# A change to a kernel

A Trainium2 kernel in raw Bass. Each change is traced through the code before it is run; then its result is given, and at the end why.

## The inputs

From the reference program:

~~~python
kernel_name = 'mk_xattn_ffn_d4_seqx_r8_385ab8'
~~~

The reference program's inputs, by name, type and shape:

~~~text
x: float32 [4, 512, 128]
ctx_1024: float32 [4, 32, 128]
mask_BxSxS2_ik1: int32 [4, 512, 32]
mask_BxS2_bk0: bool [4, 32]
L0_xattn_Wq: float32 [128, 128]
L0_xattn_bq: float32 [128]
L0_xattn_Wk: float32 [128, 128]
L0_xattn_bk: float32 [128]
L0_xattn_Wv: float32 [128, 128]
L0_xattn_bv: float32 [128]
L0_xattn_Wo: float32 [128, 128]
L0_xattn_bo: float32 [128]
L0_ffn_w_router: float32 [8, 128]
L0_ffn_w_gate: float32 [256, 128]
L0_ffn_w_down: float32 [8, 128, 256]
L1_xattn_Wq: float32 [128, 128]
L1_xattn_bq: float32 [128]
L1_xattn_Wk: float32 [128, 128]
L1_xattn_bk: float32 [128]
L1_xattn_Wv: float32 [128, 128]
L1_xattn_bv: float32 [128]
L1_ffn_Wg: float32 [128, 8]
L1_ffn_Ws1: float32 [128, 256]
L1_ffn_Ws3: float32 [128, 256]
L1_ffn_Ws2: float32 [256, 128]
L1_ffn_We1: float32 [8, 128, 256]
L1_ffn_We3: float32 [8, 128, 256]
L1_ffn_We2: float32 [8, 256, 128]
L2_xattn_q_w: float32 [128, 128]
L2_xattn_q_b: float32 [128]
L2_xattn_kv_w: float32 [128, 256]
L2_xattn_kv_b: float32 [256]
L2_xattn_proj_w: float32 [128, 128]
L2_xattn_proj_b: float32 [128]
L2_ffn_ln1_g: float32 [128]
L2_ffn_ln1_b: float32 [128]
L2_ffn_w1: float32 [512, 128]
L2_ffn_b1: float32 [512]
L2_ffn_ln2_g: float32 [512]
L2_ffn_ln2_b: float32 [512]
L2_ffn_w2: float32 [128, 512]
L2_ffn_b2: float32 [128]
L3_xattn_w_q: float32 [128, 128]
L3_xattn_b_q: float32 [128]
L3_xattn_w_k: float32 [128, 128]
L3_xattn_b_k: float32 [128]
L3_xattn_w_v: float32 [128, 128]
L3_xattn_b_v: float32 [128]
L3_xattn_w_o: float32 [128, 128]
L3_xattn_b_o: float32 [128]
L3_ffn_Wg: float32 [128, 12]
L3_ffn_Wup: float32 [12, 128, 512]
L3_ffn_bup: float32 [12, 512]
L3_ffn_Wdown: float32 [12, 512, 128]
L3_ffn_bdown: float32 [12, 128]
~~~

## The kernel

This version passes the check below. Parts that the changes do not touch are left out, as marked.

~~~python
import concourse.bass as bass
import numpy as np
from concourse import mybir
from contextlib import ExitStack
F32 = mybir.dt.float32
F16 = mybir.dt.float16
BF16 = mybir.dt.bfloat16
I32 = mybir.dt.int32
U32 = mybir.dt.uint32
U8 = mybir.dt.uint8
ALU = mybir.AluOpType
ACT = mybir.ActivationFunctionType
AX = mybir.AxisListType.X
P = 128
BATCHES, SEQ, KEYS = 4, 512, 32
TILES = SEQ // P
NTILES = BATCHES * TILES
HEADS, DEPTH = 16, 8
QUADS = 4
VCOLS = 36
E0, E1, E3 = 8, 8, 12
S1 = E1 + 1
AT_LAST = 2
CAPACITY = -(-BATCHES * SEQ * 5 // (E0 * 4))
WSCALE = 64.0
EPS = 1e-5
MAGIC = float(0x5F3759DF)
W_GATE = 0
W_DOWN0 = W_GATE + 256
W_1 = W_DOWN0 + 2 * E0 * P
W_3 = W_1 + S1 * 256
W_2 = W_3 + S1 * 256
W_UP = W_2 + S1 * 256
# ... lines 34 to 54 left out
class Chain:
    def __init__(self, eng, sem, per, rnd):
        self.eng, self.sem, self.per, self.rnd, self.at = eng, sem, per, rnd, 0
    def then(self, ins, between=None):
        self.at += 1
        ins.then_inc(self.sem, 1)
        if between:
            between()
        self.eng.wait_ge(self.sem, self.rnd * self.per + self.at)
    def done(self):
        assert self.at == self.per, (self.at, self.per)
# ... lines 66 to 69 left out
def build(nc, x, ctx, attw, cols, rows, biases, router, moe_w, mlp_w, bdown, mask1, mask2, consts, out):
    stack = ExitStack()
    with stack:
# ... lines 73 to 78 left out
        X = sb("X", [P, NTILES, P])
# ... lines 80 to 114 left out
        big = sb("big", [P, 2, 4, SEQ])
        sub = [big[:, 0, j, :].rearrange("p (h k) -> p h k", k=KEYS) for j in range(2)]
        prob = [big[:, 0, 2 + j, :] for j in range(2)]
        probT = [big[:, 1, j, :].rearrange("p (c t) -> p c t", t=P) for j in range(2)]
        hh = sb("hh", [P, 2, 4, SEQ], F16)
        hl = sb("hl", [P, 2, 4, SEQ], F16)
# ... lines 121 to 137 left out
        gsum = sb("gsum", [P, TILES])
        gden = sb("gden", [P, TILES])
        gmax = sb("gmax", [P, TILES])
        mask16 = sb("mask16", [P, TILES, E0], F16)
        before = sb("before", [P, TILES + 1, E0], F16)
        cw = sb("cw", [P, TILES, 12])
        acc = o
        bias32 = big[0:1, 1, 2:4, :].rearrange("p a b -> p (a b)")
        inv1 = mx[:, 0, 0:TILES]
        allow, penal, s1a, s1b = (big[:, 1, 2, i * P:(i + 1) * P].rearrange("p (t k) -> p t k", k=KEYS)
# ... lines 148 to 151 left out
        pb = [stack.enter_context(nc.psum_tensor(f"pb{i}", [P, 512], F32)) for i in range(8)]
        hl_f = [hl[:, j, 0:2, :].bitcast(F32).rearrange("p a b -> p (a b)").rearrange("p (c t) -> p c t", t=P)
# ... lines 154 to 158 left out
        shared = ("ln", "xn", "xT_mm", "xT", "q_mm", "q", "scores", "subbed", "exped", "pT_mm", "pT", "av",
# ... lines 160 to 164 left out
        common = ("ln", "xn", "xT_mm", "xT", "xh", "xl", "route_mm", "diff", "gexp", "dve", "cw", "up", "act", "hh",
                  "split", "down", "acc", "x")
        own = {0: ("masks", "count_mm"), 1: ("prod",), 3: ("cwT_mm", "cwT", "bias_mm", "bias")}
        F = {l: sems(f"f{l}", *common, *own[l]) for l in (0, 1, 3)}
        M = sems("m", "ln", "xn", "ln2", "xn2", "xT_mm", "xT", "up", "gelu", "dve", "n", "nT_mm", "nT", "down", "x")
        block = stack.enter_context(nc.Block())
        XADD = {"a0": (A[0]["x"], 1, 0), "f0": (F[0]["x"], 1, 0), "a1": (A[1]["x"], 1, 0), "f1": (F[1]["x"], 1, 0),
                "a2": (A[2]["x"], 1, ROUND0[2]), "f2": (M["x"], 1, 0), "a3": (A[3]["x"], 1, ROUND0[3]),
                "f3": (F[3]["x"], 1, 0)}
        SET = {"a0": (A[0], 0), "f0": (F[0], 0), "a1": (A[1], 0), "f1": (F[1], 0), "a2": (A[2], ROUND0[2]),
               "f2": (M, 0), "a3": (A[3], ROUND0[3]), "f3": (F[3], 0)}
        NEXT = {"a0": "f0", "f0": "a1", "a1": "f1", "f1": "a2", "a2": "f2", "f2": "a3", "a3": "f3", "f3": None}
        def following(stage, b, more):
            return (stage, b + 1) if more else (NEXT[stage], 0)
        ORDER = ["a0", "f0", "a1", "f1", "a2", "f2", "a3", "f3"]
        def stage_wait(eng, stage, b):
            n = ORDER.index(stage)
            if n == 0:
                eng.wait_ge(ld["x"], 16)
            else:
                s, k, done = XADD[ORDER[n - 1]]
                eng.wait_ge(s, (b + 1) * k + done)
# ... lines 187 to 192 stand in the diff
            sp.dma_start(col[:, :], cols).then_inc(ld["small"], 16)
            sp.dma_start(kc[:, :], consts).then_inc(ld["const"], 16)
            sp.dma_start(X[:, :, :], x.rearrange("(t p) d -> p t d", p=P)).then_inc(ld["x"], 16)
            sp.dma_start(aw[:, :, :], attw).then_inc(ld["att"], 16)
            sp.dma_start(row[:, :], rows.to_broadcast([P, R_COLS])).then_inc(ld["small"], 16)
# ... lines 198 to 214 left out
        def _(pool):
# ... lines 216 to 223 left out
            def keys_apart(l):
                pool.wait_ge(pre["kT"], 4)
                for b in range(BATCHES):
                    ins = nc.gpsimd.tensor_tensor(kbd[l][:, b, :, :], bcast(kT[:, l, b, :], 1, HEADS),
                                                  bcast(headm, 2, KEYS), ALU.mult)
# ... lines 229 to 231 left out
            def cut(n, at):
                dst = bass.ds((2 * at + n) * PIECE, PIECE)
                factor = scale64[:, :].to_broadcast([P, PIECE])
                pool.wait_ge(ld_w[n], 16 * (at + 1))
                nc.gpsimd.tensor_tensor(scaled[n][:, :], raw[n][:, :], factor, ALU.mult)
                nc.gpsimd.tensor_tensor(WH[:, dst], raw[n][:, :], factor, ALU.mult)
                pool.drain()
                nc.gpsimd.tensor_tensor(WL[:, dst], scaled[n][:, :], WH[:, dst], ALU.subtract)\
                    .then_inc(w["raw_used"], 1)
            with pool.Fori(0, PIECES // 2) as i:
                cut(0, i)
# ... lines 243 to 248 stand in the diff
            act.wait_ge(ld["small"], 80)
            for n, l in enumerate((0, 1, 2, 3)):
                act.wait_ge(pre["kT_mm"], n + 1)
                A_(kT[:, l, :, :], pb[n % 2][:, 0:P].rearrange("p (b k) -> p b k", k=KEYS), ACT.Identity,
                   bias=col[:, C_BK[l]:C_BK[l] + 1]).then_inc(pre["kT"], 1)
            def turned(stage, b):
                if stage in (None, "f2"):
                    return
                s, r0 = SET[stage]
                act.wait_ge(s["xT_mm"], (b + r0) + 1)
                A_(xnT[:, :], pb[6][:, :], ACT.Copy).then_inc(s["xT"], 1)
                if stage[0] == "f":
                    A_(xh[:, b, :], pb[6][:, :], ACT.Copy).then_inc(s["xh"], 1)
            def query(stage, b):
                if stage is not None and stage[0] == "a":
                    s, r0 = SET[stage]
                    l = int(stage[1])
                    act.wait_ge(s["q_mm"], (b + r0) + 1)
                    A_(qT[:, :], pb[6][:, :], ACT.Identity, bias=col[:, C_BQ[l]:C_BQ[l] + 1]).then_inc(s["q"], 1)
            def heads(l):
# ... lines 269 to 280 left out
                def body(b, left):
                    after = following(f"a{l}", b, left > 0)
                    copy(b, 0)
                    ex(b, 2)
                    copy(b, 1)
                    turned(*after)
                    ex(b, 3)
                    copy(b, 2)
                    query(*after)
                    copy(b, 3)
                    if left:
                        ex(b + 1, 0)
                    act.wait_ge(s["oT_mm"], (b + r0) + 1)
                    A_(oT[:, :], pb[7][:, :], ACT.Copy).then_inc(s["oT"], 1)
                    if left:
                        ex(b + 1, 1)
                    elif l != 2:
                        route_exp(l, 0)
                if l == 0:
                    turned("a0", 0)
                    query("a0", 0)
                ex(0, 0)
                ex(0, 1)
                with act.Fori(0, BATCHES - 2) as b:
                    body(b, 2)
                body(BATCHES - 2, 1)
# ... lines 307 to 324 stand in the diff
                    act.wait_ge(s["route_mm"], b + 1)
                    A_(gexp[:, :, 0:E1], pb[6][:, 0:TILES * E1].rearrange("p (t e) -> p t e", e=E1), ACT.Exp,
                       scale=-1.0).then_inc(s["gexp"], 1)
                else:
# ... lines 329 to 331 left out
            def moe0():
                s = F[0]
                def hidden(b, first=False):
                    for c in range(2):
                        act.wait_ge(s["up"], 2 * b + c + 1)
                        A_(big[:, 0, c, :], pb[c][:, :], ACT.Silu, scale=1.0 / WSCALE).then_inc(s["act"], 1)
                    act.wait_ge(s["act"], 2 * b + 2)
                    if not first:
                        act.wait_ge(s["down"], TILES * b)
                    A_(hh[:, 0, 0:2, :], big[:, 0, 0:2, :], ACT.Copy).then_inc(s["hh"], 1)
                def body(b, more):
                    turned(*following("f0", b, more))
                    query(*following("f0", b, more))
                    if more:
                        route_exp(0, b + 1)
                        hidden(b + 1)
                hidden(0, first=True)
                with act.Fori(0, BATCHES - 1) as b:
                    body(b, True)
                body(BATCHES - 1, False)
            def moe1():
                s = F[1]
                def hidden(b, e, j, at=0):
                    g = S1 * b + e
                    for c in range(2):
                        act.wait_ge(s["up"], 4 * g + 2 * c + 1)
                        A_(big[:, j, at + c, :], pb[c][:, :], ACT.Silu, scale=1.0 / WSCALE).then_inc(s["act"], 1)
                    for c in range(2):
                        act.wait_ge(s["prod"], 2 * g + c + 1)
                        A_(hh[:, j, at + c, :], big[:, j, at + c, :], ACT.Copy).then_inc(s["hh"], 1)
                def pair(b, p, at=0):
                    hidden(b, 2 * p + 1, 1)
                    hidden(b, 2 * p + 2, 0, at)
                def body(b, more):
                    with act.Fori(0, 2) as p:
                        pair(b, p)
                    turned(*following("f1", b, more))
                    pair(b, 2)
                    query(*following("f1", b, more))
                    if more:
                        route_exp(1, b + 1)
                    pair(b, 3, AT_LAST)
                    if more:
                        hidden(b + 1, 0, 0)
                hidden(0, 0, 0)
                with act.Fori(0, BATCHES - 1) as b:
                    body(b, True)
                body(BATCHES - 1, False)
            def moe3():
                s = F[3]
                def hidden(b, e, j):
                    g = E3 * b + e
                    for c in range(4):
                        act.wait_ge(s["up"], 4 * g + c + 1)
                        A_(big[:, j, c, :], pb[c][:, :], ACT.Gelu, scale=1.0 / WSCALE,
                           bias=col[:, bass.ds(C_BUP + 4 * e + c, 1)]).then_inc(s["act"], 1)
                        if c >= 2:
                            act.wait_ge(s["act"], 4 * g + 2 * c - 2)
                            A_(hh[:, j, 2 * c - 4:2 * c - 2, :], big[:, j, 2 * c - 4:2 * c - 2, :], ACT.Copy)\
                                .then_inc(s["hh"], 1)
# ... lines 392 to 397 left out
                def body(b, more):
                    with act.Fori(0, 2) as p:
                        pair(b, p)
                    if more:
                        turned("f3", b + 1)
                    with act.Fori(2, 4) as p:
                        pair(b, p)
                    if more:
                        route_exp(3, b + 1)
                    pair(b, 4)
                    hidden(b, E3 - 1, 1)
                    if more:
                        copy_cwT(b + 1)
                        hidden(b + 1, 0, 0)
# ... lines 412 to 416 left out
            def mlp():
                s = M
                def prep(b):
                    act.wait_ge(s["xT_mm"], b + 1)
                    A_(xnT[:, :], pb[6][:, :], ACT.Identity, scale=col[:, C_G1:C_G1 + 1],
                       bias=col[:, C_B1:C_B1 + 1]).then_inc(s["xT"], 1)
                def gelu(b, t, first=False):
# ... lines 424 to 426 left out
                    A_(big[:, 1, t, :], pb[t][:, :], ACT.Gelu).then_inc(s["gelu"], 1)
                def affine(b, t):
                    act.wait_ge(s["nT_mm"], TILES * b + t + 1)
                    if t >= 2:
                        act.wait_ge(s["down"], TILES * b + t - 1)
# ... lines 432 to 435 left out
                def body(b, left):
                    if left == 0:
                        query("a3", 0)
                    if left:
                        for t in range(TILES):
                            gelu(b + 1, t)
                    for t in range(TILES):
                        affine(b, t)
                    if left > 1:
                        prep(b + 2)
                    elif left:
                        turned("a3", 0)
# ... lines 448 to 460 left out
        def _(pe):
            mm = nc.tensor.matmul
            def pairs(dst, stat, mov, start, stop):
                (sh, sl), (mh, ml) = stat, mov
                mm(dst, sh, mh, start=start, stop=False)
                mm(dst, sl, mh, start=False, stop=False)
                return mm(dst, sh, ml, start=False, stop=stop)
# ... lines 468 to 496 left out
            def first_product(stage, b):
# ... lines 498 to 505 left out
                n, at = ((E0, 0), (E1, E0), None, (E3, E0 + E1))[l]
# ... lines 507 to 511 left out
            def heads(l):
# ... lines 513 to 556 left out
                def body(b, left):
                    after = following(f"a{l}", b, left > 0)
                    turn(b, 0)
                    scores(b, 2)
                    turn(b, 1)
                    values(b, 0)
                    turn_normal(*after)
                    scores(b, 3)
                    turn(b, 2)
                    values(b, 1)
                    first_product(*after)
                    turn(b, 3)
                    values(b, 2)
                    if left:
                        scores_next(b + 1, 0)
                    values(b, 3)
                    if left:
                        scores_next(b + 1, 1)
                    turn_values(b)
                    pe.wait_ge(s["oT"], (b + r0) + 1)
                    project(b)
# ... lines 578 to 590 left out
            def single():
                s = A[1]
                def body(b, more):
                    pe.wait_ge(s["q"], b + 1)
                    for t in range(TILES):
                        ins = mm(pb[0][:, t * KEYS:(t + 1) * KEYS], qT[:, t * P:(t + 1) * P],
                                 kT[:, 1, b, :], start=True, stop=True)
                    ins.then_inc(s["scores"], 1)
                    turn_normal(*following("a1", b, more))
                    pe.wait_ge(s["exped"], b + 1)
                    for t in range(TILES):
                        ins = nc.tensor.transpose(pb[1][0:KEYS, t * P:(t + 1) * P], s1a[:, t, :], ident)
                    ins.then_inc(s["pT_mm"], 1)
                    first_product(*following("a1", b, more))
                    pe.wait_ge(s["pT"], b + 1)
                    for t in range(TILES):
                        ins = mm(pb[4][:, t * P:(t + 1) * P], p1T[:, t * P:(t + 1) * P], v1[:, b, :],
                                 start=True, stop=True)
                    ins.then_inc(s["av"], 1)
                with pe.Fori(0, BATCHES - 1) as b:
                    body(b, True)
                body(BATCHES - 1, False)
            def moe0():
# ... lines 614 to 623 left out
                def up(b):
                    pe.wait_ge(s["xl"], b + 1)
                    for c in range(2):
                        pairs(pb[c][:, :], gate_w[c], (xh[:, b, :], xl[:, b, :]), True, True).then_inc(s["up"], 1)
                def down(b, t):
                    if t == 0:
                        pe.wait_ge(s["split"], b + 1)
                    if t >= 2:
                        pe.wait_ge(s["acc"], E0 * (TILES * b + t - 1))
                    for n in range(2):
                        for c in range(2):
                            at = W_DOWN0 + c * E0 * P + n * 512
                            tok = slice(t * P, (t + 1) * P)
                            ins = pairs(pb[2 + 2 * (t % 2) + n][:, :], (hh[:, 0, c, tok], hl[:, 0, c, tok]),
                                        (WH[:, at:at + 512], WL[:, at:at + 512]), c == 0, c == 1)
                    ins.then_inc(s["down"], 1)
                def body(b, more):
                    down(b, 0)
                    down(b, 1)
                    turn_normal(*following("f0", b, more))
                    down(b, 2)
                    first_product(*following("f0", b, more))
                    if more:
                        up(b + 1)
                    down(b, 3)
                    if more:
                        count(b + 1)
# ... lines 651 to 655 left out
                with pe.Fori(0, BATCHES - 1) as b:
                    body(b, True)
                body(BATCHES - 1, False)
            def wpair(at, n=P):
                return WH[:, bass.ds(at, n)], WL[:, bass.ds(at, n)]
            def moe1():
                s = F[1]
                def up(b, e, guard=True):
                    g = S1 * b + e
                    for c in range(2):
                        for i, base in enumerate((W_1, W_3)):
                            if guard and i:
                                pe.wait_ge(s["prod"], 2 * g + c - 1)
                            elif guard:
                                pe.wait_ge(s["act"], 2 * g + c - 1)
                            pairs(pb[2 * i + c][:, :], wpair(base + e * 256 + c * P),
                                  (xh[:, b, :], xl[:, b, :]), True, True).then_inc(s["up"], 1)
                def down(b, e, j, at=0):
                    pe.wait_ge(s["split"], S1 * b + e + 1)
                    for t in range(TILES):
                        tok = slice(t * P, (t + 1) * P)
                        for c in range(2):
                            ins = pairs(pb[4 + j][:, tok], (hh[:, j, at + c, tok], hl[:, j, at + c, tok]),
                                        wpair(W_2 + e * 256 + c * P), c == 0, c == 1)
                    ins.then_inc(s["down"], 1)
                def pair(b, p):
                    up(b, 2 * p + 1)
                    down(b, 2 * p, 0)
                    up(b, 2 * p + 2)
                    down(b, 2 * p + 1, 1)
                def body(b, more):
                    with pe.Fori(0, 2) as p:
                        pair(b, p)
                    turn_normal(*following("f1", b, more))
                    pair(b, 2)
                    first_product(*following("f1", b, more))
                    pair(b, 3)
                    if more:
                        pe.wait_ge(s["xl"], b + 2)
                        up(b + 1, 0)
                    down(b, S1 - 1, 0, AT_LAST)
                pe.wait_ge(w["raw_used"], PIECES_L1)
                pe.wait_ge(s["xl"], 1)
                up(0, 0, guard=False)
                with pe.Fori(0, BATCHES - 1) as b:
                    body(b, True)
                body(BATCHES - 1, False)
            def moe3():
                s = F[3]
                def up(b, e, guard=True):
                    g = E3 * b + e
                    for c in range(4):
                        if guard:
                            pe.wait_ge(s["act"], 4 * g - 3 + c)
                        pairs(pb[c][:, :], wpair(W_UP + e * 512 + c * P),
                              (xh[:, b, :], xl[:, b, :]), True, True).then_inc(s["up"], 1)
                def down(b, e, j):
                    pe.wait_ge(s["split"], E3 * b + e + 1)
                    for t in range(TILES):
                        tok = slice(t * P, (t + 1) * P)
                        for c in range(4):
                            ins = pairs(pb[4 + j][:, tok], (hh[:, j, c, tok], hl[:, j, c, tok]),
                                        wpair(W_DOWN3 + e * 512 + c * P), c == 0, c == 3)
                    ins.then_inc(s["down"], 1)
# ... lines 720 to 730 left out
                def pair(b, p):
                    up(b, 2 * p + 1)
                    down(b, 2 * p, 0)
                    up(b, 2 * p + 2)
                    down(b, 2 * p + 1, 1)
                def body(b, more):
                    with pe.Fori(0, 2) as p:
                        pair(b, p)
                    if more:
                        turn_normal("f3", b + 1)
                    pair(b, 2)
                    if more:
                        first_product("f3", b + 1)
                    with pe.Fori(3, 5) as p:
                        pair(b, p)
                    up(b, E3 - 1)
                    if more:
                        turn_weights(b + 1)
                    down(b, E3 - 2, 0)
                    if more:
                        bias(b + 1)
                        up(b + 1, 0)
                    down(b, E3 - 1, 1)
# ... lines 754 to 760 left out
                with pe.Fori(0, BATCHES - 1) as b:
                    body(b, True)
                body(BATCHES - 1, False)
            def mlp():
# ... lines 765 to 780 left out
                def down(b, t):
                    dst = pb[7][:, t * P:(t + 1) * P]
                    for i in range(2):
                        mm(dst, ones16[0:1, :], bias16[0:1, i, B_2:B_2 + P], start=i == 0, stop=False)
                    pe.wait_ge(s["nT"], TILES * b + t + 1)
                    for c in range(4):
                        ins = mm(dst, hl_f[t % 2][:, c, :], wq[:, 1, c * P:(c + 1) * P],
                                 start=False, stop=c == 3)
                    ins.then_inc(s["down"], 1)
                def body(b, left):
                    if left == 0:
                        first_product("a3", 0)
                    if left:
                        for t in range(TILES):
                            up(b + 1, t)
                    for t in range(TILES):
                        turn(b, t)
                        if t:
                            down(b, t - 1)
                    down(b, TILES - 1)
                    if left > 1:
                        transposes(6, xn, s["xn2"], s["xT_mm"], b + 2)
                    elif left:
                        turn_normal("a3", 0)
# ... lines 805 to 822 left out
        def _(dve):
            ts_ = nc.vector.tensor_scalar
            tt = nc.vector.tensor_tensor
# ... lines 826 to 828 left out
            ch = Chain(dve, pre["dve"], 0, 0)
            for n, l in enumerate((0, 1, 2, 3)):
# ... lines 831 to 833 left out
                if l == 1:
                    tt(v1[:, :, :], src[0:KEYS, :].rearrange("p (b d) -> p b d", d=P),
                       bcast(row[0:KEYS, bv], 1, BATCHES), ALU.add).then_inc(pre["v"], 1)
# ... lines 837 to 839 left out
                tt(vrep[:, :, :], src[:, :].rearrange("p (b d) -> p b d", d=P), bcast(row[:, bv], 1, BATCHES),
                   ALU.add).then_inc(pre["v"], 1)
# ... lines 842 to 850 left out
            tt(bias16[:, 1, :], bias32, bias16[:, 0, :], ALU.subtract).then_inc(pre["bias"], 1)
            def ln_step(k, base, ln, src, dst, done, n=P, small=norm_x):
                stats, mean, var, rstd, tmp4 = (small[i] for i in ("stats", "mean", "var", "rstd", "tmp"))
                me, se, mo, so = (stats[:, :, i] for i in (1, 2, 4, 5))
                if k > 1:
                    dve.wait_ge(ln, base + k)
# ... lines 857 to 880 left out
                ins.then_inc(ln if k < 16 else done, 1)
            def prep(stage, b, *steps):
                if stage is None:
                    return
                s, r0 = SET[stage]
                for k in steps:
                    if k == 0:
                        stage_wait(dve, stage, b)
                    ln_step(k, LN_COUNT * (b + r0), s["ln"], lambda t: X[:, TILES * b + t, :],
                            lambda t: xn[:, t, :], s["xn"])
            def ahead(stage):
                low_part(int(stage[1]), 0)
                steps, route = {"f0": (13, route0), "f1": (12, route1), "f3": (14, route3)}[stage]
                for k in range(steps):
                    route(0, k)
            def heads(l):
                s, r0 = A[l], ROUND0[l]
                def softmax(b, t, between=lambda: None):
                    dve.wait_ge(s["scores"], TILES * (b + r0) + t + 1)
                    src = pb[t % 2][:, :].rearrange("p (h k) -> p h k", k=KEYS)
                    nc.vector.reduce_max(mx[:, t % 2, :], src, AX).then_inc(s["dve"], 1)
# ... lines 902 to 905 left out
                    tt(sub[t % 2], src, bcast(mx[:, t % 2, :], 2, KEYS), ALU.subtract).then_inc(s["subbed"], 1)
                def norm(b, t, between=lambda: None):
# ... lines 908 to 911 left out
                    nc.vector.reciprocal(rinv[:, :, :], src[:, :, 32:36]).then_inc(s["dve2"], 1)
                    between()
                    dve.wait_ge(s["dve2"], TILES * (b + r0) + t + 1)
                    tt(o[:, t, :].rearrange("p (c g d) -> p c g d", g=4, d=DEPTH),
                       src[:, :, 0:32].rearrange("p c (g d) -> p c g d", d=DEPTH),
                       bcast(rinv[:, :, :], 3, DEPTH), ALU.mult).then_inc(s["normed"], 1)
                def free(b):
                    dve.wait_ge(s["xT_mm"], (b + r0) + 1)
                def body(b, left):
                    def ln(*steps):
                        if left > 1:
                            prep(f"a{l}", b + 2, *steps)
                        elif left:
                            prep(NEXT[f"a{l}"], 0, *steps)
                        elif l == 2:
                            for step in steps:
                                prep2(0, 17 + step)
                    softmax(b, 2, lambda: ln(0))
                    ln(1, 2)
                    norm(b, 0, lambda: ln(3))
                    ln(4)
                    softmax(b, 3, lambda: ln(5))
                    ln(6)
                    norm(b, 1, lambda: ln(7))
                    ln(8)
                    norm(b, 2, lambda: ln(9))
                    ln(10)
                    if left:
                        softmax(b + 1, 0, lambda: ln(11))
                        ln(12)
                        norm(b, 3, lambda: ln(13))
                        softmax(b + 1, 1, lambda: ln(14))
                        free(b + 1)
                        ln(15, 16)
                    else:
                        norm(b, 3, lambda: ln(11))
                        ln(12, 13, 14, 15, 16)
# ... lines 949 to 951 left out
                    tt(X[:, bass.ds(TILES * b, TILES), :], pb[7][:, :].rearrange("p (t d) -> p t d", d=P),
                       X[:, bass.ds(TILES * b, TILES), :], ALU.add).then_inc(s["x"], 1)
                if l == 0:
                    prep("a0", 0, *range(17))
                prep(f"a{l}", 1, *range(8))
                softmax(0, 0, lambda: prep(f"a{l}", 1, *range(8, 12)))
                softmax(0, 1, lambda: prep(f"a{l}", 1, 12, 13))
                prep(f"a{l}", 1, 14)
                free(0)
                prep(f"a{l}", 1, 15, 16)
                with dve.Fori(0, BATCHES - 2) as b:
                    body(b, 2)
                body(BATCHES - 2, 1)
                body(BATCHES - 1, 0)
# ... lines 966 to 1001 stand in the diff
                dve.wait_ge(s["xh"], b + 1)
                tt(xl[:, b, :], xnT[:, :], xh[:, b, :], ALU.subtract).then_inc(s["xl"], 1)
            def choose(k, score, n):
                it = bcast(iota[:, 0:n], 1, TILES)
# ... lines 1006 to 1010 left out
                elif k == 2:
                    ins = tt(pick[:, :, 0:n], it, bcast(topi[:, :, 0], 2, n), ALU.is_equal)
                elif k in (3, 5):
                    ins = tt(gtmp[:, :, 0:n], it, bcast(topi[:, :, (k - 1) // 2], 2, n), ALU.is_equal)
                else:
                    ins = tt(pick[:, :, 0:n], pick[:, :, 0:n], gtmp[:, :, 0:n], ALU.add)
                return ins
            def add_expert(s, b, e, n, bank, weights, aside, slot):
                dve.wait_ge(s["down"], n * b + e + 1)
                if e:
                    dve.wait_ge(s["acc"], n * b + e)
                for t in range(TILES):
                    ins = stt(acc[:, t, :], pb[bank][:, t * P:(t + 1) * P], weights(t), acc[:, t, :],
                              ALU.mult, ALU.add)
                    if t == TILES - 1:
                        ins.then_inc(s["acc"], 1)
                    aside(slot + t)
            def add_batch(s, b, count):
                dve.wait_ge(s["acc"], count * (b + 1))
                xs = X[:, bass.ds(TILES * b, TILES), :]
                tt(xs, acc[:, :, :], xs, ALU.add).then_inc(s["x"], 1)
# ... lines 1032 to 1035 left out
            def route0(b, k):
                if k == 0:
                    dve.wait_ge(F[0]["route_mm"], b + 1)
                    nc.vector.reduce_max(gmax[:, :], logits0, AX).then_inc(F[0]["dve"], 1)
                elif k == 1:
                    dve.wait_ge(F[0]["dve"], STEPS0 * b + 1)
                    tt(g0, logits0, bcast(gmax[:, :], 2, E0), ALU.subtract).then_inc(F[0]["diff"], 1)
                elif k == 2:
                    dve.wait_ge(F[0]["gexp"], b + 1)
                    nc.vector.reduce_sum(gsum[:, :], e0_, AX).then_inc(F[0]["dve"], 1)
# ... lines 1046 to 1052 left out
                elif k < 13:
                    t = k - 9
                    dve.wait_ge(F[0]["dve"], STEPS0 * b + k - 1)
                    tt(before[:, t + 1, :], before[:, t, :], mask16[:, t, :], ALU.add)\
# ... lines 1057 to 1061 left out
                else:
                    dve.wait_ge(F[0]["dve"], STEPS0 * b + k - 2)
                    if k == 14:
                        ins = tt(pk0, pk0, tm0, ALU.mult)
                    elif k == 15:
                        ins = tt(g0, e0_, pk0, ALU.mult)
                    elif k == 16:
                        ins = nc.vector.reduce_sum(gmax[:, :], g0, AX)
                    elif k == 17:
                        ins = stt(gden[:, :], gsum[:, :], 1e-6, gmax[:, :], ALU.mult, ALU.add)
                    elif k == 18:
                        ins = ts_(gsum[:, :], gden[:, :], WSCALE, None, ALU.mult)
# ... lines 1074 to 1136 left out
            def small_preparations(ch):
                dve.wait_ge(pre["abs_mm"], 1)
                ch.then(ts_(qs[:, 0, :], pb[7][:, 64:66], 1.0 / (512 * P), 1e-5, ALU.mult, ALU.max))
                ch.then(nc.vector.reciprocal(qs[:, 1, :], qs[:, 0, :]))
                ch.then(nc.vector.reciprocal(qs[:, 2, :], qs[:, 1, :]))
                for i in range(2):
                    sc, inv = qs[:, 1, i:i + 1], qs[:, 2, i:i + 1]
                    t0, t1 = big[:, 1, 2, :], big[:, 1, 3, :]
                    ch.then(ts_(t0, mw[:, i, :], sc, 0.5, ALU.mult, ALU.is_gt))
                    ch.then(ts_(t1, mw[:, i, :], sc, -0.5, ALU.mult, ALU.is_lt))
                    ch.then(tt(t0, t0, t1, ALU.subtract))
                    ch.then(stt(t1, t0, inv, mw[:, i, :], ALU.mult, ALU.subtract))
                    tt(wq[:, i, :], mw[:, i, :], t1, ALU.add).then_inc(pre["quant"], 1)
                    dve.wait_ge(pre["quant"], i + 1)
                dve.wait_ge(ld["bd"], 16)
                ts_(bd[:, :], bd[:, :], WSCALE, None, ALU.mult).then_inc(pre["quant"], 1)
                dve.wait_ge(ld["m2"], 16)
                for b in range(BATCHES):
                    ins = ts_(m2b[:, b, :, :], bcast(m2[:, b, :], 1, HEADS), -1e30, None, ALU.mult)
                ch.then(ins)
            def moe0():
                s = F[0]
                def split(b):
                    dve.wait_ge(s["hh"], b + 1)
                    tt(hl[:, 0, 0:2, :], big[:, 0, 0:2, :], hh[:, 0, 0:2, :], ALU.subtract).then_inc(s["split"], 1)
                def aside(b, more, slot):
                    if slot < 8:
                        prep(*following("f0", b, more), slot + 9)
# ... lines 1165 to 1170 left out
                    elif more and slot == 31:
                        split(b + 1)
                def add(b, more, t):
                    dve.wait_ge(s["down"], TILES * b + t + 1)
                    for n in range(E0):
                        at = 2 + 2 * (t % 2) + n // 4
                        src, weight = pb[at][:, (n % 4) * P:(n % 4 + 1) * P], cw[:, t, n:n + 1]
                        if n == 0:
                            ins = ts_(acc[:, t, :], src, weight, None, ALU.mult)
                        else:
                            dve.wait_ge(s["acc"], E0 * (TILES * b + t) + n)
                            ins = stt(acc[:, t, :], src, weight, acc[:, t, :], ALU.mult, ALU.add)
                        ins.then_inc(s["acc"], 1)
                        aside(b, more, E0 * t + n)
                def body(b, more):
                    prep(*following("f0", b, more), *range(9))
                    dve.wait_ge(s["cw"], b + 1)
                    for t in range(TILES):
                        add(b, more, t)
                    add_batch(s, b, TILES * E0)
                    if more:
                        for k in range(13, 21):
                            route0(b + 1, k)
                ch = Chain(dve, pre["dve"], 0, 0)
                abs_sums(ch)
                split(0)
# ... lines 1197 to 1199 left out
                small_preparations(ch)
                with dve.Fori(0, BATCHES - 1) as b:
                    body(b, True)
                body(BATCHES - 1, False)
            def moe1():
                s = F[1]
                def begin(b, first=False):
                    dve.wait_ge(s["cw"], b + 1)
                    nc.vector.tensor_copy(cw[:, :, 0:E1], gate[:, :, 0:E1])
                    if not first:
# ... lines 1210 to 1217 stand in the diff
                        dve.wait_ge(s["act"], 2 * (S1 * b + e) + c + 1)
# ... lines 1219 to 1229 stand in the diff
                            prep(*following("f1", b, more), slot)
                        elif more and slot == 20:
                            low_part(1, b + 1)
                        elif more and 30 <= slot < 42:
                            route1(b + 1, slot - 30)
                    def weights(e):
                        if e < E1:
                            return lambda t: cw[:, t, e:e + 1]
                        return lambda t: 1.0 / (3.0 * WSCALE)
                    for e in range(S1):
                        last = e == S1 - 1
                        if not last:
                            multiply(b, e + 1)
# ... lines 1243 to 1259 stand in the diff
            def moe3():
                s = F[3]
                def begin(b, first=False):
                    nc.vector.tensor_copy(cw[:, :, 0:E3], gate[:, :, :])
# ... lines 1264 to 1269 left out
                def split(b, e, j, half):
                    at = slice(2 * half, 2 * half + 2)
                    dve.wait_ge(s["hh"], 2 * (E3 * b + e) + half + 1)
                    ins = tt(hl[:, j, at, :], big[:, j, at, :], hh[:, j, at, :], ALU.subtract)
                    if half:
                        ins.then_inc(s["split"], 1)
                def body(b, more):
                    def aside(slot):
                        if not more:
                            return
                        if slot < 17:
                            prep("f3", b + 1, slot)
# ... lines 1282 to 1287 left out
                    for e in range(E3):
                        after = (b, e + 1) if e < E3 - 1 else (b + 1, 0)
                        for half in range(2):
                            if e < E3 - 1 or more:
                                split(*after, (e + 1) % 2, half)
                            aside(6 * e + half)
                        add_expert(s, b, e, E3, 4 + e % 2, lambda t: cw[:, t, e:e + 1], aside, 6 * e + 2)
# ... lines 1295 to 1297 left out
                for half in range(2):
                    split(0, 0, 0, half)
                dve.wait_ge(s["cw"], 1)
                begin(0, first=True)
                with dve.Fori(0, BATCHES - 1) as b:
                    body(b, True)
                body(BATCHES - 1, False)
            def prep2(b, step):
                if step < 17:
                    prep("f2", b, step)
# ... lines 1308 to 1311 left out
            def mlp():
                s = M
                def hidden_step(b, k):
                    if k < 2:
                        dve.wait_ge(s["gelu"], TILES * b + 2 * k + 2)
                    ln_step(k, 15 * b, s["dve"], lambda t: big[:, 1, t, :], None, None, 512, norm_h)
                def hidden_norm(b, t):
                    if t == 0:
                        dve.wait_ge(s["dve"], 15 * (b + 1))
                    ts_(big[:, 0, t, :], big[:, 1, t, :], norm_h["mean"][:, t:t + 1], norm_h["rstd"][:, t:t + 1],
                        ALU.subtract, ALU.mult).then_inc(s["n"], 1)
                def add(b):
                    dve.wait_ge(s["down"], TILES * b + TILES)
                    xs = X[:, bass.ds(TILES * b, TILES), :]
                    tt(xs, pb[7][:, :].rearrange("p (t d) -> p t d", d=P), xs, ALU.add).then_inc(s["x"], 1)
                def statistics(b, ahead, steps):
# ... lines 1328 to 1334 left out
                def body(b, left):
                    def ahead(step):
                        if left > 1:
                            prep2(b + 2, step)
                        else:
                            prep("a3", 0, step)
                    for t in range(TILES):
                        hidden_norm(b, t)
                        if left:
                            ahead(t)
                    if left:
                        statistics(b + 1, ahead, 34 if left > 1 else 17)
                    add(b)
# ... lines 1348 to 1422 left out
~~~

## The check

Each version is built for the chip and then run in the instruction-level simulator with its race detector on. The run must end, and the outputs must be finite and agree with the reference within bounds. A version can fail by a data race, a semaphore race, a deadlock, NaN or inf, wrong values, a read of memory that it has not written, or a refusal by the build. The simulator fills memory that was never written with NaN and refuses most reads of bytes that still belong to an earlier tile.

## Change 1, to the kernel above

~~~diff
--- before.py
+++ after.py
@@ -187,6 +187,8 @@
         def last_stage_wait(eng, b):
             s, k, done = XADD[ORDER[STAGES - 1]]
             eng.wait_ge(s, (b + 1) * k + done)
+        def place(e):
+            return (0, AT_LAST) if e == S1 - 1 else (e % 2, 0)
         @block.sync
         def _(sp):
             sp.dma_start(ctxT[:, :, :, :], ctx).then_inc(ld["small"], 16)
@@ -243,6 +245,13 @@
                 cut(1, i)
             pool.wait_ge(A[0]["x"], BATCHES)
             keys_apart(2)
+            s = F[1]
+            with pool.Fori(0, BATCHES) as b:
+                for e in range(S1):
+                    j, at = place(e)
+                    pool.wait_ge(s["hh"], 2 * (S1 * b + e) + 2)
+                    nc.gpsimd.tensor_tensor(hl[:, j, at:at + 2, :], big[:, j, at:at + 2, :], hh[:, j, at:at + 2, :],
+                                            ALU.subtract).then_inc(s["split"], 1)
         @block.scalar
         def _(act):
             A_ = nc.scalar.activation
@@ -307,18 +316,20 @@
                 body(BATCHES - 1, 0)
             def single():
                 s = A[1]
-                def body(b, more):
+                def body(b, left):
+                    after = following("a1", b, left > 0)
                     act.wait_ge(s["subbed"], b + 1)
                     A_(s1a[:, :, :], s1b[:, :, :], ACT.Exp).then_inc(s["exped"], 1)
-                    turned(*following("a1", b, more))
-                    query(*following("a1", b, more))
+                    turned(*after)
                     act.wait_ge(s["pT_mm"], b + 1)
                     A_(p1T[:, :], pb[1][0:KEYS, :], ACT.Copy).then_inc(s["pT"], 1)
-                    if not more:
+                    query(*after)
+                    if not left:
                         route_exp(1, 0)
-                with act.Fori(0, BATCHES - 1) as b:
-                    body(b, True)
-                body(BATCHES - 1, False)
+                with act.Fori(0, BATCHES - 2) as b:
+                    body(b, 2)
+                body(BATCHES - 2, 1)
+                body(BATCHES - 1, 0)
             def route_exp(l, b):
                 s = F[l]
                 if l == 1:
@@ -966,36 +977,46 @@
             def single():
                 s = A[1]
                 isq = float(np.float32(1.0) / np.sqrt(np.float32(P)))
-                def body(b, more):
+                def body(b, left):
                     def ln(*steps):
-                        prep(*following("a1", b, more), *steps)
+                        if left > 1:
+                            prep("a1", b + 2, *steps)
+                        elif left:
+                            prep("f1", 0, *steps)
                     ch = Chain(dve, s["dve"], 7, b)
                     ch.then(ts_(allow[:, :, :], m1[:, bass.ds(TILES * b, TILES), :], 0.0, None, ALU.not_equal))
                     ch.then(ts_(penal[:, :, :], allow[:, :, :], 1e10, -1e10, ALU.mult, ALU.add))
-                    ln(0, 1)
                     dve.wait_ge(s["scores"], b + 1)
                     ch.then(stt(s1b[:, :, :], pb[0][:, 0:P].rearrange("p (t k) -> p t k", k=KEYS), isq,
-                                allow[:, :, :], ALU.mult, ALU.mult), lambda: ln(2))
-                    ch.then(tt(allow[:, :, :], s1b[:, :, :], penal[:, :, :], ALU.add), lambda: ln(3))
-                    ch.then(nc.vector.reduce_max(gmax[:, :], allow[:, :, :], AX), lambda: ln(4))
+                                allow[:, :, :], ALU.mult, ALU.mult))
+                    ch.then(tt(allow[:, :, :], s1b[:, :, :], penal[:, :, :], ALU.add))
+                    ch.then(nc.vector.reduce_max(gmax[:, :], allow[:, :, :], AX))
                     tt(s1b[:, :, :], allow[:, :, :], bcast(gmax[:, :], 2, KEYS), ALU.subtract)\
                         .then_inc(s["subbed"], 1)
-                    ln(*range(5, 17))
+                    ln(*range(7))
                     dve.wait_ge(s["exped"], b + 1)
-                    ch.then(nc.vector.reduce_sum(gsum[:, :], s1a[:, :, :], AX))
-                    ch.then(nc.vector.reciprocal(inv1[:, :], gsum[:, :]))
+                    ch.then(nc.vector.reduce_sum(gsum[:, :], s1a[:, :, :], AX), lambda: ln(7))
+                    ch.then(nc.vector.reciprocal(inv1[:, :], gsum[:, :]), lambda: ln(8))
                     ch.done()
-                    if not more:
+                    ln(*range(9, 15))
+                    if left:
+                        dve.wait_ge(s["xT_mm"], b + 2)
+                    ln(15, 16)
+                    if not left:
                         ahead("f1")
                     dve.wait_ge(s["av"], b + 1)
                     for t in range(TILES):
                         ins = stt(X[:, TILES * b + t, :], pb[4][:, t * P:(t + 1) * P], inv1[:, t:t + 1],
                                   X[:, TILES * b + t, :], ALU.mult, ALU.add)
                     ins.then_inc(s["x"], 1)
+                prep("a1", 1, *range(15))
+                dve.wait_ge(s["xT_mm"], 1)
+                prep("a1", 1, 15, 16)
                 dve.wait_ge(ld["m1"], 16)
-                with dve.Fori(0, BATCHES - 1) as b:
-                    body(b, True)
-                body(BATCHES - 1, False)
+                with dve.Fori(0, BATCHES - 2) as b:
+                    body(b, 2)
+                body(BATCHES - 2, 1)
+                body(BATCHES - 1, 0)
             def low_part(l, b):
                 s = F[l]
                 dve.wait_ge(s["xT"], b + 1)
@@ -1210,8 +1231,6 @@
                         dve.wait_ge(s["x"], b)
                     nc.vector.memset(acc[:, :, :], 0.0).then_inc(s["diff"], 1)
                     dve.wait_ge(s["diff"], b + 1)
-                def place(e):
-                    return (0, AT_LAST) if e == S1 - 1 else (e % 2, 0)
                 def multiply(b, e):
                     j, at = place(e)
                     for c in range(2):
@@ -1219,11 +1238,6 @@
                         dve.wait_ge(s["up"], 4 * (S1 * b + e) + 2 * c + 2)
                         stt(big[:, j, at + c, :], pb[2 + c][:, :], 1.0 / WSCALE, big[:, j, at + c, :],
                             ALU.mult, ALU.mult).then_inc(s["prod"], 1)
-                def split(b, e):
-                    j, at = place(e)
-                    dve.wait_ge(s["hh"], 2 * (S1 * b + e) + 2)
-                    tt(hl[:, j, at:at + 2, :], big[:, j, at:at + 2, :], hh[:, j, at:at + 2, :], ALU.subtract)\
-                        .then_inc(s["split"], 1)
                 def body(b, more):
                     def aside(slot):
                         if slot < 17:
@@ -1243,17 +1257,12 @@
                         elif more:
                             multiply(b + 1, 0)
                         add_expert(s, b, e, S1, 4 + e % 2, weights(e), aside, 5 * e)
-                        if not last:
-                            split(b, e + 1)
-                        elif more:
-                            split(b + 1, 0)
                         aside(5 * e + 4)
                     add_batch(s, b, S1)
                     if more:
                         begin(b + 1)
                 begin(0, first=True)
                 multiply(0, 0)
-                split(0, 0)
                 with dve.Fori(0, BATCHES - 1) as b:
                     body(b, True)
                 body(BATCHES - 1, False)
~~~

### Trace

1. The diff, in order.
   - `place(e)` moves to the scope of `build`: (0, 2) for e = 8, else (e % 2, 0).
   - Pool gains a loop of 4 x 9 subtractions after `keys_apart(2)`. It reads `big` and `hh`, writes `hl`, waits F[1] `hh`, increments F[1] `split`.
   - ACT `single`: `query` moves behind the `p1T` copy, and the loop becomes 2 trips plus bodies 2 and 3.
   - DVE `single`: normalisation now runs two batches ahead through `xn`, with a prelude for batch 1 and new waits on A[1] `xT_mm`.
   - DVE `moe1`: `split` and its waits on `hh` go, and `place` is taken from outside.

2. Names and operands. `multiply` still calls `place(e)`, found in the enclosing scope, and `F` exists before the block. The Pool operands are SBUF only: `big` float32, `hh` and `hl` F16, shape [128, 2, 512]. No PSUM is touched, so the Trainium skill's ban on GpSimd with PSUM is kept. Starts agree in partition. Pool already uses `tensor_tensor` with `ALU.subtract` for `WL`. No allocation grows.

3. Does Pool read finished bytes? For g = 9b + e, ACT waits `s["prod"], 2 * g + c + 1` before each copy into `hh`, and Pool waits 2g + 2. For g = 0: DVE products 1 and 2, ACT copies 1 and 2, then Pool at 2. For b = 1, e = 4, g = 13: Pool waits 28, after product 28. For g = 35: 72 of 72. The chain DVE, ACT, Pool covers both halves of `big` and `hh`.

4. Can ACT overwrite `big` or `hh` while Pool still reads, now that Pool runs apart from DVE? Slot j = 0 is used by e = 0 and then e = 2. PE issues `up(1)`, `down(0)`, `up(2)`, `down(1)`. `down(0)` begins with `pe.wait_ge(s["split"], S1 * b + e + 1)`, so `up(2)` starts after Pool finished e = 0. ACT `hidden(2)` waits `up`, and DVE `multiply(2)` waits `act` and `up`. All new writers of the slot therefore follow the read.

5. The batch seam needs its own check, since 9 is odd. The tail of PE is `up(7)`, `down(6)`, `up(8)`, `down(7)`, `up(b+1,0)`, `down(8)`. e = 0 of the next batch reuses (0, 0), last used by e = 6, whose `down` is earlier. Then `up(b+1,1)` reuses j = 1 of e = 7, also finished. e = 8 sits in `big[:, 0, 2:4]`, and its next use, `up(b+1,8)`, is long after `down(8)`. No overlap arises.

6. `hl` against PE reads: Pool writes slot e + 2 after `hh` of e + 2, hence after `up(e+2)`, which PE issues after `down(e)`. The Trainium skill states that matmuls complete in program order, so the old `hl` has been read. `split` is now raised only by Pool, 36 times; PE waits 1 to 36. DVE increments are gone, so no double count. Consecutive Pool subtractions share no data, so the lack of a barrier between Q7 cores is harmless.

7. Entry and exit. The first Pool write of `hl` depends on `up` of F[1], behind all `moe0` matmuls on PE. The last Pool read, e = 8 of b = 3, precedes `down`, which DVE waits in `add_expert`; DVE then starts stage a2 and writes `sub`. ACT writes of `prob` wait for DVE there. Thus `big[:, 0, 2]` is safe in a2.

8. What did the removed DVE wait on `hh` also order? Reuse of `big` by `multiply` is covered by `act` and `up` in step 4. `add_expert` keeps `down`, which now implies `split` and `hh`. For deadlock: DVE does `multiply(e+1)` and then waits `down(e)`; that needs `split(e)`, `hh(e)`, `prod(e)`, all produced earlier. `up(e+1)` needs the activations and products of e. Pool reaches its loop after the weight cuts and A[0] `x`; the printed cuts need only their DMA loads. The DMA lines are left out.

9. `single`, prelude on DVE: `prep("a1", 1, *range(15))`, wait `xT_mm` >= 1, then steps 15 and 16. Batch 0 was prepared in the last body of `moe0` by slots 0 to 7 (steps 9 to 16) after steps 0 to 8. PE turns it in that body too, so `xT_mm` reaches 1. Are 15 and 16 the only steps that write `xn`? `ln_step` is partly omitted, but `heads` places its `free` wait at precisely that point.

10. Trips. Body 0: DVE prepares batch 2, waiting `xT_mm` >= 2. PE body 0 turns batch 1 after `scores`, needing `xn` 2 from the prelude. Body 1: prepares batch 3, waits 3; PE turns batch 2, prepared in body 0. Body 2: prepares f1 batch 0, waits 4; PE turns batch 3. Its `stage_wait` asks A[1] `x` >= 1, met by body 0. Body 3: `ln` does nothing, and PE turns f1 batch 0 already prepared. Each set is prepared once and in the order PE asks for. F[0] `x` is complete for batches 1 to 3.

11. Chain count: allow, penal, product, sum of penalty, max, sum, reciprocal make 7, equal to `Chain(..., 7, b)`. Removing the filler between dependent operations is safe because `then` waits after every one. The `subbed` result reaches ACT through its semaphore, and DVE waits `exped` before touching `s1b` again. `between` only places normalisation steps before the wait, with their own `ln` counts.

12. ACT order. PE: scores, turn, transposes raising `pT_mm`, `first_product`, then `pT`. ACT: exp, `turned`, `p1T` copy, `query`. `pT_mm` needs `exped`; `first_product` needs `xT` from `turned`, already issued; `query` follows. No cycle. `qT` is rewritten after `q_mm`, which follows the score matmuls on PE. `p1T` is rewritten after the next `pT_mm`, which follows the previous value matmuls. `pb[6]` is turned into again only after PE waited `q`.

13. Body 3: `ahead("f1")` waits `xT` and routing of f1 before `av`. ACT does `turned("f1", 0)`, the copy, then `route_exp(1, 0)`; PE gives `pT_mm` before the routing product. Each wait has an earlier producer. `inv1` lies in `mx`, and `ahead` keeps its place between the reciprocal and the use of `inv1`, with the route lines partly omitted.

14. Weighing. The riskiest new access is Pool reading `big` and `hh` while ACT and DVE move to a later expert; it is closed by `pe.wait_ge(s["split"], S1 * b + e + 1)` ahead of `up(e+2)` on PE. The second is `xn` reuse, closed by `dve.wait_ge(s["xT_mm"], b + 2)`. No fault is found on the printed lines; the remaining doubt lies in omitted lines. The forecast is that the version passes.

Verdict before the run: it passes the check (chance of passing: 87 in 100).

### Result

The version failed with a data race.

~~~text
PsumBankConflict: PSUM bank conflict (core 0): PE WRITE(pb4) and the earlier DVE READ(pb4) both use PSUM bank 4, partitions 0-31, and nothing orders them: the earlier instruction is DVE instruction #843 and engine PE is only synchronized with DVE instructions through #837.
Prior Instruction I-7657 : DVE TensorScalarPtr out=[dt.float32@o_set+384:[[512, 128], [1, 128]]] in=[dt.float32@pb4_set+384:[[512, 128], [1, 128]], 0.005208333333333333, dt.float32@o_set+384:[[512, 128], [1, 128]]] op0=AluOpType.mult reverse0=False op1=AluOpType.add reverse1=False apply_transpose=False is_tensor_scalar_addr=False is_scalar_tensor_tensor=True is_tensor_tensor_scan=False negate_second_output=False  update:S[f1_acc]++1
Current Instruction I-2461 :  PE Matmult out=[dt.float32@pb4_set:[[512, 128], [1, 128]]] in=[dt.float16@WH_set:R[PE_tmp_2459][[21504, 128], [1, 128]], dt.float16@hh_set:[[4096, 128], [1, 128]]] start_tensor_calc=True stop_tensor_calc=False tile_size=(128, 128) tile_position=(0, 0) 
~~~

## Trying a fix

The message sets a PE matmul writing `pb4`, reading `hh` at offset 0, against DVE #843, the last scaled addition of expert 8 (0.005208 is 1/(3 x 64), update `f1_acc`); PE knows DVE only through #837. Since S1 is 9, expert 8 and expert 0 of the next batch both use bank 4. DVE issues `multiply(b + 1, 0)`, then `add_expert(..., 8, ...)`, and formerly `split(b + 1, 0)` last. The change removed that DVE `split`, so the Pool one needs only the earlier products, through `hh`. Elsewhere `multiply(b, e + 2)` follows the addition of e, which covers both banks. A repair must order the first split of a batch after nine more `acc` counts. Pool is chosen because it restores exactly that edge and leaves `up(b + 1, 1)` free.

~~~diff
--- before.py
+++ after.py
@@ -250,4 +250,6 @@
                 for e in range(S1):
                     j, at = place(e)
+                    if e == 0:
+                        pool.wait_ge(s["acc"], S1 * b)
                     pool.wait_ge(s["hh"], 2 * (S1 * b + e) + 2)
                     nc.gpsimd.tensor_tensor(hl[:, j, at:at + 2, :], big[:, j, at:at + 2, :], hh[:, j, at:at + 2, :],
~~~

At b = 1 Pool waits for 9, reached by the last addition of expert 8, and PE's `split` wait carries that order to bank 4. At b = 0 the wait for 0 is met at once. Expert 8 needs only its own earlier split, and `up(b + 1, 0)` precedes `down(b, 8)`, so no cycle forms. Later `acc` counts depend on the new split. The remaining risk is a fault in the `single` part or in omitted lines, hidden until now. Chance of passing: 88 in 100.

The patched version passed the check.

The run confirms that the missing order was the only fault this check finds here; the patched version was not run on a chip. The wait cures it, and Pool still does all the `split` subtractions of `moe1`. What it gives up is an overlap: Pool's subtraction for expert 0 of a batch can no longer run beside the last additions of the batch before. By the printed lines, the same wait ahead of PE's `down(b, 2 * p, 0)`, which is expert 0 when `p` is 0, would order the bank and keep that overlap; it was not run. So the try's sentence that a repair must order the first split is too strict: with expert 8 in bank 4, only the first write of `pb[4]` in the next batch has to follow the additions of expert 8.

## Why change 1 failed

The rule is that two engines may use one PSUM bank and quadrant only if something orders them, whatever columns they touch. Before the change, the DVE increment of `split`, issued behind `add_expert(b, 8)`, carried that order to PE at the batch seam.

The Trainium skill's PSUM page says that the hardware does not arbitrate: overlapping accesses by two engines to one bank and quadrant raise an error and spoil data, so a run on a chip can end with an error and wrong values (not run).

The trace in hindsight. Step 8 asked what the removed code also ordered, but looked only at its wait on `hh`: "Reuse of `big` by `multiply` is covered". The removed `then_inc(s["split"], 1)` also told PE that the preceding `add_expert` reads were over. Step 5 visited the exact seam and placed e = 8 apart in `big`, yet concluded "No overlap arises" without its PSUM bank. Step 14 then named only SBUF risks, and placed the remaining doubt in omitted lines although the deciding lines are printed.

Nor does `up(b + 1, 1)`, which PE issues ahead of `down(b + 1, 0, 0)`, supply the edge: its highest `prod` wait is 2g with g = S1 * (b + 1) + 1, met by `multiply(b + 1, 0)`. The patched version supplies it through the `acc` count, raised by the additions themselves.

To carry over. When an instruction that raises a semaphore moves to another engine, list the earlier reads and writes on the old engine that its increment also covered, and check the reuse of each buffer and PSUM bank they touch, including the loop seam where an odd count makes one bank serve two neighbours.
